# A change to a kernel

A Trainium2 kernel in raw Bass. Each change is traced through the code before it is run; then its result is given, and at the end why.

## The inputs

The reference program's inputs, by name, type and shape:

~~~text
x: float32 [128, 128, 256]
adj: float32 [128, 128]
L0_gnn_Wq: float32 [256, 256]
L0_gnn_bq: float32 [256]
L0_gnn_Wk: float32 [256, 256]
L0_gnn_bk: float32 [256]
L0_gnn_Wv: float32 [256, 256]
L0_gnn_bv: float32 [256]
L0_gnn_Wo: float32 [256, 256]
L0_gnn_bo: float32 [256]
L0_ffn_Wg: float32 [256, 8]
L0_ffn_bg: float32 [8]
L0_ffn_W1: float32 [8, 256, 384]
L0_ffn_b1: float32 [8, 384]
L0_ffn_W2: float32 [8, 384, 256]
L0_ffn_b2: float32 [8, 256]
~~~

## The kernel

This version passes the check below. Parts that the changes do not touch are left out, as marked.

~~~python
from contextlib import ExitStack
import concourse.bass as bass
from concourse import mybir
F32 = mybir.dt.float32
F32R = mybir.dt.float32r
BF16 = mybir.dt.bfloat16
I32 = mybir.dt.int32
U32 = mybir.dt.uint32
ALU = mybir.AluOpType
ACT = mybir.ActivationFunctionType
AX = mybir.AxisListType
P = 128
HEADS = 8
HEAD_DIM = 32
TOP_K = 2
EPS = 1e-5
MASKED = -1000000000.0
# ... lines 18 to 24 stand in the diff
    KB = D // P
    HB = HID // P
# ... lines 27 to 33 stand in the diff
    ctx = ExitStack()
    with ctx:
        def keep(name, shape, dt):
            return ctx.enter_context(nc.sbuf_tensor(name, shape, dt))
        w1 = keep("w1", [P, 2, EXPERTS, KB * HID], F32R)
        w2 = keep("w2", [P, 2, EXPERTS, HB * D], F32R)
        ident = keep("ident", [P, P], F32)
        slots = keep("slots", [P, TOP_K, GRAPHS], F32)
        outputs_at = keep("outputs_at", [P, TOP_K, GRAPHS], I32)
# ... lines 43 to 55 stand in the diff
        RING = 4
        raw = ctx.enter_context(nc.sbuf_tensor("raw", [P, RING, KB * HID], F32))
        loaded = [ctx.enter_context(nc.semaphore(f"w_loaded{k}")) for k in range(RING)]
        split_high = ctx.enter_context(nc.semaphore("w_split_high"))
        split_low = ctx.enter_context(nc.semaphore("w_split_low"))
        ident_zero = ctx.enter_context(nc.semaphore("ident_zero"))
        ident_done = ctx.enter_context(nc.semaphore("ident_done"))
        raw_attn = ctx.enter_context(nc.sbuf_tensor("raw_attn", [P, 4, KB * D], F32))
        attn_loaded = [ctx.enter_context(nc.semaphore(f"attn_loaded{k}")) for k in range(4)]
        q_scaled = ctx.enter_context(nc.semaphore("q_scaled"))
        attn_high = ctx.enter_context(nc.semaphore("attn_high"))
        block = ctx.enter_context(nc.Block())
# ... lines 68 to 71 left out
        def _(sp):
            for k, w in enumerate((Wq, Wk, Wv, Wo)):
                sp.dma_start(raw_attn[:, k, :].rearrange("p (k d) -> p k d", k=KB),
                             w.rearrange("(k p) d -> p k d", p=P)).then_inc(attn_loaded[k], 16)
            for n, (src, _, blocks, _) in enumerate(pieces):
                if n >= RING:
                    sp.wait_ge(split_low, n - RING + 1)
                sp.dma_start(raw[:, n % RING, :].rearrange("p (k h) -> p k h", k=blocks), src).then_inc(
                    loaded[n % RING], 16)
        @block.scalar
        def _(act):
            act.wait_ge(attn_loaded[0], 16)
            act.activation(raw_attn[:, 0, :], raw_attn[:, 0, :], ACT.Copy, scale=SCALE).then_inc(q_scaled, 1)
            act.wait_ge(q_scaled, 1)
            for k in range(4):
                act.wait_ge(attn_loaded[k], 16)
                act.activation(wall[:, HIGH, k], raw_attn[:, k, :].rearrange("p (k d) -> p k d", k=KB),
                               ACT.Copy).then_inc(attn_high, 1)
            for n, (_, dst, _, e) in enumerate(pieces):
                act.wait_ge(loaded[n % RING], 16 * (n // RING + 1))
                act.activation(dst[:, HIGH, e, :], raw[:, n % RING, :], ACT.Copy).then_inc(split_high, 1)
        @block.vector
        def _(dve):
            for k in range(4):
                dve.wait_ge(attn_high, k + 1)
                dve.tensor_tensor(wall[:, LOW, k], raw_attn[:, k, :].rearrange("p (k d) -> p k d", k=KB),
                                  wall[:, HIGH, k], ALU.subtract)
            for n, (_, dst, _, e) in enumerate(pieces):
                dve.wait_ge(split_high, n + 1)
                dve.tensor_tensor(dst[:, LOW, e, :], raw[:, n % RING, :], dst[:, HIGH, e, :],
                                  ALU.subtract).then_inc(split_low, 1)
        @block.gpsimd
        def _(pool):
            pool.memset(ident[:], 0.0).then_inc(ident_zero, 1)
            pool.wait_ge(ident_zero, 1)
# ... lines 107 to 113 stand in the diff
    UNROLL = 8
    CONSTS = 1 + 1 + 2 * KB + 3
    L_STATS, L_NEWTON, L_NORM, L_XT, L_QK, L_V = 4, 6, 7, 8, 10, 11
    L_SPREAD, L_S, L_PT, L_PV, L_OT, L_RES, L_X1 = 12, 13, 14, 15, 16, 16, 17
    L_STATS2, L_NEWTON2, L_NORM2, L_GT, L_TOP, L_BEST, L_RANK, L_SLOT = 18, 20, 21, 22, 23, 24, 25, 25
    L_LAST = L_SLOT + 1
    HEAD_STEPS = -(-L_LAST // UNROLL) * UNROLL
    assert GRAPHS % UNROLL == 0
    with ExitStack() as ctx:
        def sb(name, shape, dt=F32):
            return ctx.enter_context(nc.sbuf_tensor(name, shape, dt))
        def pb(name, shape):
            return ctx.enter_context(nc.psum_tensor(name, shape, F32))
        def sem(name):
            return ctx.enter_context(nc.semaphore(name))
# ... lines 129 to 134 left out
        before = sb("before", [P, P], BF16)
# ... lines 136 to 155 left out
        x1 = sb("x1", [P, 8, D])
# ... lines 157 to 178 left out
        total_ps = ps_o[:, 336:336 + EXPERTS]
        x_loaded = [sem(f"x_loaded{k}") for k in range(8)]
        k_spread = [sem(f"k_spread{k}") for k in range(2)]
# ... lines 182 to 188 stand in the diff
         x1_done, stats2_done, moments2_done, normed2, gT_mm, gT_done, gate_mm, logits_done, top_done,
         chosen_done, either_done, rank_mm, placed, chain_slot, slot_done, newton_step, newton_done) = (sem(n) for n in (
             "const_high const_low const_ready consts_pool chain_pool chain_dve held stats_done moments_done normed "
# ... lines 192 to 195 left out
        def hold(eng, semaphore, count):
            eng.wait_ge(semaphore, count)
            eng.sem_inc(held, 1)
# ... lines 199 to 212 left out
        def newton_run(base, u, lag, newton_lag):
            first = (u - lag) // 2 * 2 + newton_lag
# ... lines 215 to 217 left out
        block = ctx.enter_context(nc.Block())
        @block.sync
        def _(sp):
# ... lines 221 to 228 left out
            def step(base, u, live):
# ... lines 230 to 257 left out
        def _(pe):
            def step(base, u, live):
# ... lines 260 to 349 left out
                if live(L_RANK) and (u - L_RANK) % 2 == 1:
                    pair, pp = pair_of(base, u, L_RANK), (u - L_RANK) // 2 % 2
# ... lines 352 to 386 left out
        def _(act):
# ... lines 388 to 390 left out
            def step(base, u, live):
# ... lines 392 to 446 left out
        def _(dve):
# ... lines 448 to 459 left out
            def step(base, u, live):
# ... lines 461 to 543 left out
                if live(L_BEST) and (u - L_BEST) % 2 == 1:
                    i, pair = graph(base, u, L_BEST), pair_of(base, u, L_BEST)
# ... lines 546 to 555 left out
                    dve.tensor_tensor(either[:, pp], chosen[:, pp, 0], chosen[:, pp, 1],
                                      ALU.add).then_inc(either_done, 1)
                if live(L_TOP):
# ... lines 559 to 562 left out
                    dve.tensor_tensor(logits[:, k, :], gate_ps, bg_all[:],
                                      ALU.add).then_inc(logits_done, 1)
                if live(L_X1):
# ... lines 566 to 570 left out
                    dve.tensor_tensor(x1[:, k, :], ps_vo[:, 1, :], xres[:, k % 2, :], ALU.add).then_inc(x1_done, 1)
# ... lines 572 to 581 left out
                if live(L_SLOT) and (u - L_SLOT) % 2 == 1:
                    i, pair = graph(base, u, L_SLOT), pair_of(base, u, L_SLOT)
                    pp, k = (u - L_SLOT) // 2 % 2, (u - L_SLOT) // 2 % 4
                    if old(base, u, L_SLOT, 8):
                        dve.wait_ge(scattered[k], 16 * 4 * (turns(base, u - 1, L_SLOT, 8) - 1))
                    dve.wait_ge(rank_mm, pair + 1)
# ... lines 588 to 596 stand in the diff
                    dve.wait_ge(chain_slot, 3 * pair + 2)
                    dve.tensor_reduce(slot_f[:, pp], picked[:, pp], AX.X, ALU.add).then_inc(chain_slot, 1)
                    dve.wait_ge(chain_slot, 3 * pair + 3)
                    dve.tensor_copy(slot_i[:, k], slot_f[:, pp]).then_inc(slot_done, 1)
                    dve.tensor_copy(slots[:, :, bass.ds(graph(base, u, L_SLOT + 1), 2)], slot_f[:, pp])
            run(dve, step)
        @block.gpsimd
        def _(pool):
# ... lines 605 to 609 left out
            for e in range(EXPERTS):
                pool.memset(expert_id[:, e:e + 1], float(e)).then_inc(consts_pool, 1)
            pool.wait_ge(const_loaded, 16 * CONSTS)
            ROUND = 14
            def rsqrt(run_before, var, root, shifted, square):
                n = [0]
                def then(instruction):
                    n[0] += 1
                    if n[0] == ROUND:
                        instruction.then_inc(newton_done, 1)
                    else:
                        instruction.then_inc(newton_step, 1)
                        hold(pool, newton_step, run_before * (ROUND - 1) + n[0])
# ... lines 623 to 631 left out
            def step(base, u, live):
                if (live(L_NEWTON) or live(L_NEWTON2)) and u % 2 == 0:
                    norms = slice(0 if live(L_NEWTON) else 1, 2 if live(L_NEWTON2) else 1)
                    if live(L_NEWTON):
                        hold(pool, moments_done, graph(base, u, L_NEWTON) + 2)
                    if live(L_NEWTON2):
                        hold(pool, moments2_done, graph(base, u, L_NEWTON2) + 2)
                    k = (u - L_NEWTON) % 4
                    rsqrt(pair_of(base, u, L_NEWTON), moments[:, norms, k:k + 2, 1], rstd[:, norms, k:k + 2],
                          newton[:, 0, norms, :], newton[:, 1, norms, :])
                if live(L_X1):
                    k = (u - L_X1) % 2
                    pool.wait_ge(xres_loaded[k], 16 * turns(base, u, L_X1, 2))
                    pool.tensor_tensor(xres[:, k, :], xres[:, k, :], bo_all[:], ALU.add).then_inc(xres_biased, 1)
                if live(L_SLOT) and (u - L_SLOT) % 2 == 1:
                    i, pair = graph(base, u, L_SLOT), pair_of(base, u, L_SLOT)
                    k = (u - L_SLOT) // 2 % 4
                    hold(pool, slot_done, pair + 1)
                    for g in range(2):
                        for c in range(TOP_K):
                            pool.indirect_dma_start(
                                rows_dram, bass.IndirectOffsetOnAxis(slot_i[:, k, c, g:g + 1], axis=0),
                                xn2[:, (u - L_SLOT - 1 + g) % 8, :], None).then_inc(scattered[k], 16)
# ... lines 655 to 662 stand in the diff
    GROUP, BITS = UNROLL, 3
# ... lines 664 to 672 stand in the diff
        def pb(name, shape):
            return ctx.enter_context(nc.psum_tensor(name, shape, F32))
        def sem(name):
            return ctx.enter_context(nc.semaphore(name))
        b1_all = sb("b1_all", [P, EXPERTS, HID])
        b2_all = sb("b2_all", [P, EXPERTS, D])
        zeros = sb("zeros", [P, D])
        tile_i = sb("tile_i", [1, ENTRIES], I32)
# ... lines 681 to 698 stand in the diff
        biased = sb("biased", [P, 2, HID])
        hidden = sb("hidden", [P, 2, HID])
        hT = [sb(f"hT{h}", [P, 2, HB, P], F32R) for h in (HIGH, LOW)]
        y = sb("y", [P, 4, D])
        ps_xT = pb("ps_xT", [P, 2, 512])
# ... lines 704 to 724 stand in the diff
            return base * (UNROLL // ring) + ((u - lag) // ring + 1)
        def old(base, u, lag, back):
            return not isinstance(base, int) or tile(base, u, lag) >= back
        block = ctx.enter_context(nc.Block())
        @block.gpsimd
# ... lines 730 to 758 stand in the diff
                        min_val=0, max_val=LAST_ROW)[1]
# ... lines 760 to 771 stand in the diff
                sp.wait_ge(y_stored[k], 16 * (TILES // 4))
        def load_experts(engine, base):
            packed = nc.values_load_multi_w_load_instructions(
                tile_experts[0:1, bass.ds(base, 2)], engines=[engine], min_val=0,
                max_val=2 ** (GROUP * BITS) - 1)[1]
# ... lines 777 to 783 stand in the diff
                    j, buf = tile(base, u, L_F1), (u - L_F1) % 2
                    e = experts_of[GROUP + u - L_F1]
# ... lines 786 to 811 left out
                if live(L_F2):
# ... lines 813 to 817 left out
                    for n, (hb, (a, b)) in enumerate((hb, ab) for hb in range(HB) for ab in PASSES):
                        mm = pe.matmul(ps_y[:, buf, 0:D], hT[a][:, buf, hb, :],
                                       w2[:, b, bass.ds(e, 1), hb * D:(hb + 1) * D],
                                       start=n == 0, stop=n == 3 * HB - 1)
                    mm.then_inc(y_mm, 1)
            experts_of = []
            pe.wait_ge(table_done, 1)
# ... lines 825 to 831 stand in the diff
                        act.wait_ge(h_mm, j - 1)
                    act.wait_ge(xT_mm, j + 1)
                    act.activation(xT[HIGH][:, buf], ps_xT[:, buf, 0:KB * P].rearrange("p (k n) -> p k n", k=KB),
                                   ACT.Copy).then_inc(xT_high, 1)
                if live(L_HT):
                    j, buf = tile(base, u, L_HT), (u - L_HT) % 2
                    if old(base, u, L_HT, 2):
                        act.wait_ge(y_mm, j - 1)
                    act.wait_ge(hT_mm, j + 1)
                    act.activation(hT[HIGH][:, buf], ps_hT[:, buf, 0:HID].rearrange("p (k n) -> p k n", k=HB),
                                   ACT.Copy).then_inc(hT_high, 1)
                if live(L_F1):
                    j, buf = tile(base, u, L_F1), (u - L_F1) % 2
                    if old(base, u, L_F1, 2):
                        act.wait_ge(hT_mm, j - 1)
                    act.wait_ge(h_biased, j + 1)
# ... lines 848 to 895 stand in the diff
                    j, buf = tile(base, u, L_F1), (u - L_F1) % 2
                    e = experts_of[GROUP + u - L_F1]
# ... lines 898 to 900 left out
                    dve.tensor_tensor(biased[:, buf, :].unsqueeze(1), ps_h[:, buf, 0:HID].unsqueeze(1),
                                      b1_all[:, bass.ds(e, 1), :], ALU.add).then_inc(h_biased, 1)
                if live(L_XT):
                    j, buf = tile(base, u, L_XT), (u - L_XT) % 2
                    dve.wait_ge(xT_high, j + 1)
                    dve.tensor_tensor(xT[LOW][:, buf], ps_xT[:, buf, 0:KB * P].rearrange("p (k n) -> p k n", k=KB),
                                      xT[HIGH][:, buf], ALU.subtract).then_inc(xT_low, 1)
                if live(L_HT):
                    j, buf = tile(base, u, L_HT), (u - L_HT) % 2
                    dve.wait_ge(hT_high, j + 1)
                    dve.tensor_tensor(hT[LOW][:, buf], ps_hT[:, buf, 0:HID].rearrange("p (k n) -> p k n", k=HB),
                                      hT[HIGH][:, buf], ALU.subtract).then_inc(hT_low, 1)
                if live(L_F2):
                    j, buf, k = tile(base, u, L_F2), (u - L_F2) % 2, (u - L_F2) % 4
                    e = experts_of[GROUP + u - L_F2]
                    if old(base, u, L_F2, 4):
                        dve.wait_ge(y_stored[k], 16 * (turns(base, u, L_F2, 4) - 1))
# ... lines 918 to 1014 stand in the diff
    import numpy as _np
    import concourse.bacc as _bacc
    from concourse.bass_utils import run_bass_kernel_spmd as _run
    nc = _bacc.Bacc("TRN2", target_bir_lowering=False, num_devices=1)
    arrays, args = {}, []
    for name in _INS:
        a = _np.ascontiguousarray(inputs[name])
        arrays[f"in_{name}"] = a
# ... lines 1023 to 1034 stand in the diff
~~~

## The check

Each version is built for the chip and then run in the instruction-level simulator with its race detector on. The run must end, and the outputs must be finite and agree with the reference within bounds. A version can fail by a data race, a semaphore race, a deadlock, NaN or inf, wrong values, a read of memory that it has not written, or a refusal by the build. The simulator fills memory that was never written with NaN and refuses most reads of bytes that still belong to an earlier tile.

## Change 1, to the kernel above

~~~diff
--- before.py
+++ after.py
@@ -18,7 +18,11 @@
 RSQRT_MAGIC = float(0x5F3759DF)
 PASSES = ((0, 0), (1, 0), (0, 1))
 HIGH, LOW = 0, 1
-def build(nc, x, adj, Wq, bq, Wk, bk, Wv, bv, Wo, bo, Wg, bg, W1, b1, W2, b2, out, x1_dram, rows_dram, expert_dram):
+def tile_counts(graphs, experts):
+    full = graphs // 2 * TOP_K
+    return full + experts, full + experts + full + 2 * experts
+def build(nc, x, adj, Wq, bq, Wk, bk, Wv, bv, Wo, bo, Wg, bg, W1, b1, W2, b2, out, x1_dram, rows_dram,
+          expert_dram0, expert_dram1):
     GRAPHS, N, D = x.shape
     EXPERTS, _, HID = W1.shape
     TOKENS = GRAPHS * N
@@ -27,7 +31,7 @@
     RG = P // HEAD_DIM
     HH = HEADS // RG
     CAP = TOKENS + P
-    TILES = TOKENS * TOP_K // P + EXPERTS
+    FIRST_TILES, TILES = tile_counts(GRAPHS, EXPERTS)
     assert N == P and KB == 2 and HH == 2
     x_rows = x.rearrange("g n d -> (g n) d")
     out_rows = out.rearrange("g n d -> (g n) d")
@@ -43,13 +47,16 @@
         top_scores = keep("top_scores", [P, TOP_K, GRAPHS], F32)
         counts = keep("counts", [P, EXPERTS], F32)
         count_rows = keep("count_rows", [P, EXPERTS], F32)
+        half_counts = keep("half_counts", [P, 2, EXPERTS], F32)
         wall = keep("attn_w", [P, 2, 4, KB, D], F32R)
         setup_weights(nc, Wq, Wk, Wv, Wo, W1, W2, wall, w1, w2, ident, EXPERTS, D, HID)
         attention(nc, x_rows, adj, wall, bq, bk, bv, bo, Wg, bg, ident, slots, top_scores,
-                  counts, count_rows, x1_dram, rows_dram, GRAPHS, D, EXPERTS, CAP)
-        experts(nc, b1, b2, w1, w2, ident, counts, count_rows, slots, outputs_at, rows_dram, expert_dram, EXPERTS, D, HID, CAP,
-                TILES, TOKENS * TOP_K // P)
-        combine(nc, outputs_at, top_scores, x1_dram, expert_dram, out_rows, GRAPHS, D)
+                  counts, count_rows, half_counts, x1_dram, rows_dram, GRAPHS, D, EXPERTS, CAP)
+        with ExitStack() as ends_ctx:
+            sums = Sums(nc, ends_ctx, top_scores, outputs_at, x1_dram, out_rows, D, GRAPHS)
+            experts(nc, b1, b2, w1, w2, ident, count_rows, half_counts, slots, outputs_at, rows_dram,
+                    (expert_dram0, expert_dram1), sums, GRAPHS, EXPERTS, D, HID, CAP, FIRST_TILES, TILES)
+            last_sums(nc, sums, expert_dram1, GRAPHS)
 def setup_weights(nc, Wq, Wk, Wv, Wo, W1, W2, wall, w1, w2, ident, EXPERTS, D, HID):
     KB, HB = D // P, HID // P
     with ExitStack() as ctx:
@@ -107,7 +114,7 @@
             pool.affine_select(out=ident[:], in_=ident[:], compare_op=ALU.not_equal, fill=1.0, base=0,
                                pattern=[[-1, P]], channel_multiplier=1).then_inc(ident_done, 1)
 def attention(nc, x_rows, adj, wall, bq, bk, bv, bo, Wg, bg, ident, slots, top_scores,
-              counts, count_rows, x1_dram, rows_dram, GRAPHS, D, EXPERTS, CAP):
+              counts, count_rows, half_counts, x1_dram, rows_dram, GRAPHS, D, EXPERTS, CAP):
     KB, RG, HH = D // P, P // HEAD_DIM, HEADS * HEAD_DIM // P
     VW = HEAD_DIM + 1
     SCALE = float(HEAD_DIM) ** -0.5
@@ -182,7 +189,7 @@
         xres_loaded = [sem(f"xres_loaded{k}") for k in range(2)]
         x1_stored = [sem(f"x1_stored{k}") for k in range(8)]
         scattered = [sem(f"scattered{k}") for k in range(4)]
-        const_loaded, zero_stored = sem("const_loaded"), sem("zero_stored")
+        const_loaded, counted = sem("const_loaded"), sem("counted")
         (const_high, const_low, const_ready, consts_pool, chain_pool, chain_dve, held, stats_done, moments_done, normed,
          xT_mm, xT_high, xT_low, qk_mm, qk_high, qk_low, v_mm, v_done, s_mm, max_done, exp_done,
          pT_mm, pT_done, pv_mm, denom_done, o_done, oT_mm, oT_high, oT_low, proj_mm, xres_biased,
@@ -588,9 +595,11 @@
                     dve.tensor_tensor(place[:, pp], rank_ps,
                                       count_rows[:].unsqueeze(1).broadcast_to([P, 2, EXPERTS]),
                                       ALU.add).then_inc(placed, 1)
-                    dve.tensor_tensor(counts[:], total_ps, counts[:], ALU.add)
+                    dve.tensor_tensor(counts[:], total_ps, counts[:], ALU.add).then_inc(counted, 1)
                     dve.wait_ge(placed, 2 * pair + 1)
                     dve.tensor_tensor(count_rows[:], total_ps, count_rows[:], ALU.add).then_inc(placed, 1)
+                    dve.wait_ge(counted, pair + 1)
+                    dve.tensor_copy(half_counts[:, bass.ds(pair // (GRAPHS // 4), 1), :], counts[:].unsqueeze(1))
                     for c in range(TOP_K):
                         dve.tensor_tensor(picked[:, pp, c], chosen[:, pp, c], place[:, pp],
                                           ALU.mult).then_inc(chain_slot, 1)
@@ -655,8 +664,8 @@
             run(pool, step)
             for k in range(4):
                 pool.wait_ge(scattered[k], 64 * (GRAPHS // 8))
-def experts(nc, b1, b2, w1, w2, ident, counts, count_rows, slots, outputs_at, rows_dram, expert_dram, EXPERTS, D, HID, CAP,
-            TILES, FEWEST_TILES):
+def experts(nc, b1, b2, w1, w2, ident, count_rows, half_counts, slots, outputs_at, rows_dram, expert_drams, sums,
+            GRAPHS, EXPERTS, D, HID, CAP, FIRST_TILES, TILES):
     KB, HB = D // P, HID // P
     UNROLL = 8
     L_XT, L_F1, L_HT, L_F2, L_STORE = 3, 4, 5, 6, 7
@@ -664,9 +673,11 @@
     GROUPS = TILES // GROUP + 2
     ENTRIES = GROUPS * GROUP
     assert EXPERTS <= 2 ** BITS and GROUP * BITS <= 24 and L_F2 <= GROUP
-    LAST_ROW = EXPERTS * CAP + (TILES - FEWEST_TILES - 1) * P
+    SPARE = 2 * EXPERTS
+    LAST_ROW = EXPERTS * CAP + (SPARE - 1) * P
+    FIRST = FIRST_TILES + GROUP
     HEAD_STEPS = -(-L_STORE // UNROLL) * UNROLL
-    assert TILES % UNROLL == 0
+    assert TILES % UNROLL == 0 and FIRST_TILES % UNROLL == 0
     with ExitStack() as ctx:
         def sb(name, shape, dt=F32):
             return ctx.enter_context(nc.sbuf_tensor(name, shape, dt))
@@ -681,18 +692,21 @@
         tile_f = sb("tile_f", [1, ENTRIES])
         past = sb("past", [1, ENTRIES])
         tile_expert_f = sb("tile_expert_f", [1, ENTRIES])
-        tile_first = sb("tile_first", [1, ENTRIES])
         tile_row_f = sb("tile_row_f", [1, ENTRIES])
         place_value = sb("place_value", [1, GROUPS, GROUP])
         packed_f = sb("packed_f", [1, GROUPS])
         tile_experts = sb("tile_experts", [1, GROUPS], I32)
         tile_row = sb("tile_row", [1, ENTRIES], I32)
-        count_i = sb("count_i", [P, EXPERTS], I32)
-        tiles_of = sb("tiles_of", [P, EXPERTS])
-        jump = sb("jump", [P, EXPERTS])
+        padded_counts = sb("padded_counts", [P, 3, EXPERTS])
+        count_i = sb("count_i", [P, 3, EXPERTS], I32)
+        tiles_end = sb("tiles_end", [P, 2, EXPERTS])
+        tiles_start = sb("tiles_start", [P, EXPERTS + 1])
+        tiles_of = sb("tiles_of", [P, 2, EXPERTS])
+        gap = sb("gap", [P, 2, EXPERTS])
+        skipped = sb("skipped", [P, 1])
         closer = sb("closer", list(slots.shape))
         moved_slots = sb("moved_slots", list(slots.shape))
-        tiles_upto = sb("tiles_upto", [1, EXPERTS])
+        tiles_upto = sb("tiles_upto", [1, 2, EXPERTS])
         pad_row = sb("pad_row", [1, EXPERTS], I32)
         rows = sb("rows", [P, 4, D])
         xT = [sb(f"rowsT{h}", [P, 2, KB, P], F32R) for h in (HIGH, LOW)]
@@ -704,21 +718,39 @@
         ps_h = pb("ps_h", [P, 2, 512])
         ps_hT = pb("ps_hT", [P, 2, 512])
         ps_y = pb("ps_y", [P, 2, 512])
-        bias_loaded, padded = sem("bias_loaded"), sem("padded")
+        bias_loaded, padded, pad_done, gap_done = sem("bias_loaded"), sem("padded"), sem("pad_done"), sem("gap_done")
         rows_loaded = [sem(f"rows_loaded{k}") for k in range(4)]
         y_stored = [sem(f"y_stored{k}") for k in range(4)]
         (tile_iota, zeros_done, moved, table_step, table_done, xT_mm, xT_high, xT_low, h_mm, h_biased, gelu_done,
          hT_mm, hT_high, hT_low, y_mm, y_done) = (sem("e_" + n) for n in (
              "tile_iota zeros_done moved table_step table_done xT_mm xT_high xT_low h_mm h_biased gelu_done "
              "hT_mm hT_high hT_low y_mm y_done").split())
+        STORES_SECOND = FIRST_TILES // UNROLL
+        SUMS_FROM = STORES_SECOND + 1
+        SUMS_TO = SUMS_FROM + GRAPHS // 2 // sums.UNROLL
+        TURNS = TILES // UNROLL
+        assert L_STORE < UNROLL and SUMS_TO < TURNS
         def run(eng, step):
-            for t in range(HEAD_STEPS):
-                step(t // UNROLL, t % UNROLL, lambda lag: t >= lag)
-            with eng.Fori(HEAD_STEPS // UNROLL, TILES // UNROLL) as base:
+            always = lambda lag: True
+            def alone(turn):
                 for u in range(UNROLL):
-                    step(base, u, lambda lag: True)
-            for t in range(TILES, TILES + L_STORE + 1):
-                step(t // UNROLL, t % UNROLL, lambda lag: t - lag < TILES)
+                    t = turn * UNROLL + u
+                    step(turn, u, lambda lag: lag <= t < lag + TILES, int(t - L_STORE >= FIRST_TILES))
+            def turns_from(first, end, half):
+                with eng.Fori(first, end) as base:
+                    for u in range(UNROLL):
+                        step(base, u, always, half, first == SUMS_FROM + 1)
+            alone(0)
+            turns_from(1, STORES_SECOND, 0)
+            alone(STORES_SECOND)
+            for u in range(UNROLL):
+                step(SUMS_FROM, u, always, 1, True)
+            turns_from(SUMS_FROM + 1, SUMS_TO, 1)
+            for turn in range(SUMS_TO, TURNS + 1):
+                alone(turn)
+        def sum_turn(base, u):
+            turn = base - SUMS_FROM
+            return turn * sums.UNROLL + u // 2, turn, u // 2
         def tile(base, u, lag):
             return base * UNROLL + (u - lag)
         def turns(base, u, lag, ring):
@@ -730,29 +762,46 @@
         def _(pool):
             pool.iota(tile_i[:], pattern=[[1, ENTRIES]], base=-GROUP, channel_multiplier=0).then_inc(tile_iota, 1)
             pool.memset(zeros[:], 0.0).then_inc(zeros_done, 1)
-            pool.wait_ge(table_done, 1)
+            pool.wait_ge(gap_done, 1)
+            H = GRAPHS // 2
+            halves = (slice(0, H), slice(H, GRAPHS))
+            pool.tensor_scalar(moved_slots[:, :, halves[0]], slots[:, :, halves[0]], 0.0, None, ALU.add).then_inc(moved, 1)
+            pool.tensor_scalar(moved_slots[:, :, halves[1]], slots[:, :, halves[1]], skipped[:, 0:1], None,
+                               ALU.subtract).then_inc(moved, 1)
             for e in range(1, EXPERTS):
                 if e > 1:
-                    pool.wait_ge(moved, 2 * e - 2)
-                pool.tensor_scalar(closer[:], slots[:], float(e * CAP), jump[:, e - 1:e], ALU.is_ge,
-                                   ALU.mult).then_inc(moved, 1)
-                pool.wait_ge(moved, 2 * e - 1)
-                pool.tensor_tensor(moved_slots[:], (slots if e == 1 else moved_slots)[:], closer[:],
-                                   ALU.add).then_inc(moved, 1)
-            pool.wait_ge(moved, 2 * EXPERTS - 2)
+                    pool.wait_ge(moved, 4 * e - 2)
+                for half, graphs in enumerate(halves):
+                    pool.tensor_scalar(closer[:, :, graphs], slots[:, :, graphs], float(e * CAP),
+                                       gap[:, half, e - 1:e], ALU.is_ge, ALU.mult).then_inc(moved, 1)
+                pool.wait_ge(moved, 4 * e)
+                for half, graphs in enumerate(halves):
+                    pool.tensor_tensor(moved_slots[:, :, graphs], moved_slots[:, :, graphs], closer[:, :, graphs],
+                                       ALU.subtract).then_inc(moved, 1)
+            pool.wait_ge(moved, 4 * EXPERTS - 2)
             pool.tensor_copy(outputs_at[:], moved_slots[:]).then_inc(moved, 1)
+            pool.wait_ge(moved, 4 * EXPERTS - 1)
+            for k in range(4):
+                pool.wait_ge(y_stored[k], 16 * (FIRST_TILES // 4))
+            for k in range(sums.UNROLL):
+                sums.gather(pool, k, k, expert_drams[0], False)
+            with pool.Fori(1, GRAPHS // 2 // sums.UNROLL) as turn:
+                for k in range(sums.UNROLL):
+                    sums.gather(pool, turn * sums.UNROLL + k, k, expert_drams[0], True)
         @block.sync
         def _(sp):
             sp.wait_ge(zeros_done, 1)
-            for n in range(TILES - FEWEST_TILES):
+            for n in range(SPARE):
                 at = EXPERTS * CAP + n * P
                 sp.dma_start(rows_dram[at:at + P, :], zeros[:]).then_inc(padded, 16)
+            sp.wait_ge(pad_done, 1)
+            fill = nc.values_load_multi_w_load_instructions(
+                pad_row[0:1, :], engines=[mybir.EngineType.SP], min_val=0, max_val=EXPERTS * CAP - P)[1]
+            for e in range(EXPERTS):
+                sp.dma_start(rows_dram[bass.ds(fill[e], P), :], zeros[:]).then_inc(padded, 16)
             sp.wait_ge(table_done, 1)
-            for e in range(EXPERTS):
-                at = sp.value_load(pad_row[0:1, e:e + 1], min_val=e * CAP, max_val=(e + 1) * CAP - P)
-                sp.dma_start(rows_dram[bass.ds(at, P), :], zeros[:]).then_inc(padded, 16)
-            sp.wait_ge(padded, 16 * (TILES - FEWEST_TILES + EXPERTS))
-            def step(base, u, live):
+            sp.wait_ge(padded, 16 * (SPARE + EXPERTS))
+            def step(base, u, live, half, summing=False):
                 if u == 0:
                     starts[:] = nc.values_load_multi_w_load_instructions(
                         tile_row[0:1, bass.ds(base * UNROLL + GROUP, UNROLL)], engines=[mybir.EngineType.SP],
@@ -760,12 +809,19 @@
                 if live(L_STORE):
                     j, k = tile(base, u, L_STORE), (u - L_STORE) % 4
                     sp.wait_ge(y_done, j + 1)
-                    sp.dma_start(expert_dram[bass.ds(j * P, P), :], y[:, k, :]).then_inc(y_stored[k], 16)
+                    sp.dma_start(expert_drams[half][bass.ds((j - half * FIRST_TILES) * P, P), :],
+                                 y[:, k, :]).then_inc(y_stored[k], 16)
                 if live(0):
                     j, k = tile(base, u, 0), u % 4
                     if old(base, u, 0, 4):
                         sp.wait_ge(xT_mm, j - 3)
                     sp.dma_start(rows[:, k, :], rows_dram[bass.ds(starts[u], P), :]).then_inc(rows_loaded[k], 16)
+                if summing and u % 2 == 0:
+                    g, turn, k = sum_turn(base, u)
+                    again = not isinstance(base, int)
+                    if again:
+                        sums.store(sp, g - sums.UNROLL, k)
+                    sums.load(sp, g, k, again)
             starts = []
             run(sp, step)
             for k in range(4):
@@ -777,7 +833,7 @@
             return [number // 2 ** (BITS * n) % 2 ** BITS for number in packed for n in range(GROUP)]
         @block.tensor
         def _(pe):
-            def step(base, u, live):
+            def step(base, u, live, half, summing=False):
                 if u == 0:
                     experts_of[:] = load_experts(mybir.EngineType.PE, base)
                 if live(L_F1):
@@ -825,7 +881,7 @@
             run(pe, step)
         @block.scalar
         def _(act):
-            def step(base, u, live):
+            def step(base, u, live, half, summing=False):
                 if live(L_XT):
                     j, buf = tile(base, u, L_XT), (u - L_XT) % 2
                     if old(base, u, L_XT, 2):
@@ -848,48 +904,67 @@
                     act.activation(hidden[:, buf, :], biased[:, buf, :], ACT.Gelu).then_inc(gelu_done, 1)
             act.dma_start(b1_all[:], b1.partition_broadcast(P)).then_inc(bias_loaded, 16)
             act.dma_start(b2_all[:], b2.partition_broadcast(P)).then_inc(bias_loaded, 16)
+            sums.exp_of_gates(act)
             run(act, step)
         @block.vector
         def _(dve):
             n = [0]
-            def then(instruction):
-                instruction.then_inc(table_step, 1)
-                n[0] += 1
+            def then(*instructions):
+                for instruction in instructions:
+                    instruction.then_inc(table_step, 1)
+                n[0] += len(instructions)
                 dve.wait_ge(table_step, n[0])
-            for g in range(GROUP):
-                then(dve.memset(place_value[:, :, g:g + 1], float(2 ** (BITS * g))))
+            then(dve.tensor_copy(pad_row[:], count_rows[0:1, :]),
+                 dve.tensor_scalar(padded_counts[:, 0:2, :], half_counts[:], float(P - 1), None, ALU.add),
+                 dve.tensor_copy(padded_counts[:, 2, :], half_counts[:, 0, :]),
+                 dve.memset(tiles_start[:], 0.0),
+                 dve.memset(tile_expert_f[:], 0.0),
+                 *[dve.memset(place_value[:, :, g:g + 1], float(2 ** (BITS * g))) for g in range(GROUP)])
+            dve.sem_inc(pad_done, 1)
+            then(dve.tensor_copy(count_i[:], padded_counts[:]))
+            then(dve.tensor_scalar(count_i[:], count_i[:], 7, None, ALU.logical_shift_right))
+            then(dve.tensor_copy(tiles_end[:], count_i[:, 0:2, :]),
+                 dve.tensor_copy(tiles_start[:, 0:EXPERTS], count_i[:, 2, :]))
+            then(dve.tensor_copy(tiles_of[:, 0, :], tiles_end[:, 0, :]),
+                 dve.tensor_tensor(tiles_of[:, 1, :], tiles_end[:, 1, :], tiles_start[:, 0:EXPERTS], ALU.subtract),
+                 dve.tensor_copy(gap[:, 0, :], tiles_end[:, 0, :]),
+                 dve.tensor_tensor(gap[:, 1, :], tiles_end[:, 1, :], tiles_start[:, 1:EXPERTS + 1], ALU.subtract),
+                 dve.tensor_scalar(skipped[:], tiles_start[:, 0:1], float(P), None, ALU.mult))
+            then(dve.tensor_scalar(gap[:], gap[:], -float(P), float(CAP), ALU.mult, ALU.add),
+                 dve.tensor_copy(tiles_upto[:, 0, :], tiles_of[0:1, 0, :]),
+                 dve.tensor_scalar(tiles_upto[:, 1, :], tiles_of[0:1, 1, :], 0.0, None, ALU.add),
+                 dve.tensor_scalar(tiles_upto[:, 1, 0:1], tiles_of[0:1, 1, 0:1], float(FIRST_TILES), None, ALU.add))
+            dve.sem_inc(gap_done, 1)
+            for e in range(1, EXPERTS):
+                then(dve.tensor_tensor(tiles_upto[:, :, e:e + 1], tiles_upto[:, :, e - 1:e], tiles_of[0:1, :, e:e + 1],
+                                       ALU.add))
             dve.wait_ge(tile_iota, 1)
             then(dve.tensor_copy(tile_f[:], tile_i[:]))
-            then(dve.tensor_copy(pad_row[:], count_rows[0:1, :]))
-            then(dve.tensor_scalar(tiles_of[:], counts[:], float(P - 1), None, ALU.add))
-            then(dve.tensor_copy(count_i[:], tiles_of[:]))
-            then(dve.tensor_scalar(count_i[:], count_i[:], 7, None, ALU.logical_shift_right))
-            then(dve.tensor_copy(tiles_of[:], count_i[:]))
-            then(dve.tensor_scalar(jump[:], tiles_of[:], float(P), -float(CAP), ALU.mult, ALU.add))
-            then(dve.tensor_copy(tiles_upto[:], tiles_of[0:1, :]))
-            for e in range(1, EXPERTS):
-                then(dve.tensor_tensor(tiles_upto[:, e:e + 1], tiles_upto[:, e - 1:e], tiles_of[0:1, e:e + 1], ALU.add))
-            then(dve.memset(tile_expert_f[:], 0.0))
-            then(dve.memset(tile_first[:], 0.0))
+            parts = (slice(0, FIRST), slice(FIRST, ENTRIES))
+            then(dve.tensor_scalar(tile_row_f[:, parts[0]], tile_f[:, parts[0]], float(P), None, ALU.mult),
+                 dve.tensor_scalar(tile_row_f[:, parts[1]], tile_f[:, parts[1]], -float(FIRST_TILES), float(P),
+                                   ALU.add, ALU.mult))
+            then(dve.tensor_scalar(tile_row_f[:, parts[1]], tile_row_f[:, parts[1]], skipped[0:1, 0:1], None, ALU.add))
             for e in range(EXPERTS):
-                then(dve.tensor_scalar(past[:], tile_f[:], tiles_upto[:, e:e + 1], None, ALU.is_ge))
-                then(dve.tensor_tensor(tile_expert_f[:], tile_expert_f[:], past[:], ALU.add))
-                then(dve.scalar_tensor_tensor(out=tile_first[:], in0=past[:], scalar=tiles_of[0:1, e:e + 1],
-                                              in1=tile_first[:], op0=ALU.mult, op1=ALU.add))
-            then(dve.tensor_tensor(tile_f[:], tile_f[:], tile_first[:], ALU.subtract))
-            then(dve.tensor_scalar(tile_f[:], tile_f[:], float(P), None, ALU.mult))
-            then(dve.scalar_tensor_tensor(out=tile_row_f[:], in0=tile_expert_f[:], scalar=float(CAP),
-                                          in1=tile_f[:], op0=ALU.mult, op1=ALU.add))
-            then(dve.tensor_scalar(tile_row_f[:], tile_row_f[:], 0.0, float(LAST_ROW), ALU.max, ALU.min))
-            then(dve.tensor_copy(tile_row[:], tile_row_f[:]))
-            then(dve.tensor_scalar(tile_expert_f[:], tile_expert_f[:], float(EXPERTS - 1), None, ALU.min))
-            then(dve.tensor_tensor(place_value[:], place_value[:], tile_expert_f[:].rearrange("o (g n) -> o g n", n=GROUP),
-                                   ALU.mult))
+                then(*[dve.tensor_scalar(past[:, part], tile_f[:, part], tiles_upto[:, half, e:e + 1],
+                                         gap[0:1, half, e:e + 1], ALU.is_ge, ALU.mult)
+                       for half, part in enumerate(parts)],
+                     *[dve.scalar_tensor_tensor(out=tile_expert_f[:, part], in0=tile_f[:, part],
+                                                scalar=tiles_upto[:, half, e:e + 1], in1=tile_expert_f[:, part],
+                                                op0=ALU.is_ge, op1=ALU.add)
+                       for half, part in enumerate(parts)])
+                then(dve.tensor_tensor(tile_row_f[:], tile_row_f[:], past[:], ALU.add))
+            then(dve.tensor_scalar(tile_row_f[:], tile_row_f[:], 0.0, float(LAST_ROW), ALU.max, ALU.min),
+                 dve.tensor_scalar(tile_expert_f[:], tile_expert_f[:], float(EXPERTS - 1), None, ALU.min))
+            then(dve.tensor_copy(tile_row[:], tile_row_f[:]),
+                 dve.tensor_tensor(place_value[:], place_value[:],
+                                   tile_expert_f[:].rearrange("o (g n) -> o g n", n=GROUP), ALU.mult))
             then(dve.tensor_reduce(packed_f[:], place_value[:], AX.X, ALU.add))
             dve.tensor_copy(tile_experts[:], packed_f[:]).then_inc(table_done, 1)
+            sums.make_gates(dve)
             dve.wait_ge(table_done, 1)
             dve.wait_ge(bias_loaded, 32)
-            def step(base, u, live):
+            def step(base, u, live, half, summing=False):
                 if u == 0:
                     experts_of[:] = load_experts(mybir.EngineType.DVE, base)
                 if live(L_F1):
@@ -918,97 +993,100 @@
                     dve.wait_ge(y_mm, j + 1)
                     dve.tensor_tensor(y[:, k, :].unsqueeze(1), ps_y[:, buf, 0:D].unsqueeze(1),
                                       b2_all[:, bass.ds(e, 1), :], ALU.add).then_inc(y_done, 1)
+                if summing and u % 2 == 1:
+                    g, turn, k = sum_turn(base, u)
+                    sums.add(dve, g, turn, k, not isinstance(base, int))
             experts_of = []
             run(dve, step)
-def combine(nc, outputs_at, top_scores, x1_dram, expert_dram, out_rows, GRAPHS, D):
+class Sums:
     UNROLL = 4
-    with ExitStack() as ctx:
+    def __init__(self, nc, ctx, top_scores, outputs_at, x1_dram, out_rows, D, GRAPHS):
         def sb(name, shape, dt=F32):
             return ctx.enter_context(nc.sbuf_tensor(name, shape, dt))
         def sem(name):
             return ctx.enter_context(nc.semaphore(name))
-        gates = sb("gates", [P, TOP_K, GRAPHS])
-        gate_sum = sb("gate_sum", [P, GRAPHS])
-        index = sb("index", [P, 4, TOP_K], I32)
-        x1 = sb("c_x1", [P, 4, D])
-        y = sb("c_y", [P, 4, TOP_K, D])
-        part = sb("part", [P, 4, D])
-        total = sb("total", [P, 4, D])
-        x1_loaded = [sem(f"c_x1_loaded{k}") for k in range(4)]
-        y_gathered = [sem(f"c_y_gathered{k}") for k in range(4)]
-        out_stored = [sem(f"out_stored{k}") for k in range(4)]
-        gate_step, gate_exp, gates_done, index_done, part_done, total_done, held = (sem("c_" + n) for n in (
-            "gate_step gate_exp gates_done index_done part_done total_done held").split())
-        block = ctx.enter_context(nc.Block())
+        self.top_scores, self.outputs_at, self.x1_dram, self.out_rows = top_scores, outputs_at, x1_dram, out_rows
+        ring = self.UNROLL
+        self.gates = sb("gates", [P, TOP_K, GRAPHS])
+        self.gate_sum = sb("gate_sum", [P, GRAPHS])
+        self.index = sb("index", [P, ring, TOP_K], I32)
+        self.x1 = sb("c_x1", [P, ring, D])
+        self.y = sb("c_y", [P, ring, TOP_K, D])
+        self.part = sb("part", [P, ring, D])
+        self.total = sb("total", [P, ring, D])
+        self.x1_loaded = [sem(f"c_x1_loaded{k}") for k in range(ring)]
+        self.y_gathered = [sem(f"c_y_gathered{k}") for k in range(ring)]
+        self.out_stored = [sem(f"out_stored{k}") for k in range(ring)]
+        (self.gate_step, self.gate_exp, self.gates_done, self.index_done, self.part_done, self.total_done,
+         self.held) = (sem("c_" + n) for n in (
+             "gate_step gate_exp gates_done index_done part_done total_done held").split())
+    def load(self, sp, i, k, again):
+        if again:
+            sp.wait_ge(self.part_done, i - (self.UNROLL - 1))
+        sp.dma_start(self.x1[:, k, :], self.x1_dram[bass.ds(i * P, P), :]).then_inc(self.x1_loaded[k], 16)
+    def store(self, sp, i, k):
+        sp.wait_ge(self.total_done, i + 1)
+        sp.dma_start(self.out_rows[bass.ds(i * P, P), :], self.total[:, k, :]).then_inc(self.out_stored[k], 16)
+    def gather(self, pool, i, k, expert_dram, again):
+        if again:
+            pool.wait_ge(self.total_done, i - (self.UNROLL - 1))
+            pool.sem_inc(self.held, 1)
+        pool.tensor_copy(self.index[:, k, :].unsqueeze(2), self.outputs_at[:, :, bass.ds(i, 1)]).then_inc(
+            self.index_done, 1)
+        pool.wait_ge(self.index_done, i + 1)
+        pool.sem_inc(self.held, 1)
+        for c in range(TOP_K):
+            pool.indirect_dma_start(self.y[:, k, c, :], None, expert_dram,
+                                    bass.IndirectOffsetOnAxis(self.index[:, k, c:c + 1], axis=0)).then_inc(
+                                        self.y_gathered[k], 16)
+    def exp_of_gates(self, act):
+        act.wait_ge(self.gate_step, 1)
+        act.activation(self.gates[:, 1, :], self.gate_sum[:], ACT.Exp).then_inc(self.gate_exp, 1)
+    def make_gates(self, dve):
+        gates, gate_sum, top_scores = self.gates, self.gate_sum, self.top_scores
+        dve.tensor_tensor(gate_sum[:], top_scores[:, 1, :], top_scores[:, 0, :], ALU.subtract).then_inc(self.gate_step, 1)
+        dve.wait_ge(self.gate_exp, 1)
+        dve.tensor_scalar(gate_sum[:], gates[:, 1, :], 1.0, None, ALU.add).then_inc(self.gate_step, 1)
+        dve.wait_ge(self.gate_step, 2)
+        dve.reciprocal(gates[:, 0, :], gate_sum[:]).then_inc(self.gate_step, 1)
+        dve.wait_ge(self.gate_step, 3)
+        dve.tensor_tensor(gates[:, 1, :], gates[:, 1, :], gates[:, 0, :], ALU.mult).then_inc(self.gates_done, 1)
+        dve.wait_ge(self.gates_done, 1)
+    def add(self, dve, i, turn, k, again):
+        if again:
+            dve.wait_ge(self.out_stored[k], turn * 16)
+        dve.wait_ge(self.x1_loaded[k], turn * 16 + 16)
+        dve.wait_ge(self.y_gathered[k], turn * 32 + 32)
+        dve.scalar_tensor_tensor(out=self.part[:, k, :], in0=self.y[:, k, 0, :], scalar=self.gates[:, 0, bass.ds(i, 1)],
+                                 in1=self.x1[:, k, :], op0=ALU.mult, op1=ALU.add).then_inc(self.part_done, 1)
+        dve.wait_ge(self.part_done, i + 1)
+        dve.scalar_tensor_tensor(out=self.total[:, k, :], in0=self.y[:, k, 1, :],
+                                 scalar=self.gates[:, 1, bass.ds(i, 1)], in1=self.part[:, k, :], op0=ALU.mult,
+                                 op1=ALU.add).then_inc(self.total_done, 1)
+def last_sums(nc, sums, expert_dram, GRAPHS):
+    RING = sums.UNROLL
+    FIRST, TURNS = GRAPHS // 2 // RING, GRAPHS // RING
+    with nc.Block() as block:
         @block.sync
         def _(sp):
-            def load(i, k, again):
-                if again:
-                    sp.wait_ge(part_done, i - 3)
-                sp.dma_start(x1[:, k, :], x1_dram[bass.ds(i * P, P), :]).then_inc(x1_loaded[k], 16)
-            def store(i, k):
-                sp.wait_ge(total_done, i + 1)
-                sp.dma_start(out_rows[bass.ds(i * P, P), :], total[:, k, :]).then_inc(out_stored[k], 16)
-            for i in range(4):
-                load(i, i, False)
-            with sp.Fori(1, GRAPHS // UNROLL) as base:
-                for u in range(UNROLL):
-                    store(base * UNROLL + (u - UNROLL), u)
-                    load(base * UNROLL + u, u, True)
-            for i in range(GRAPHS - 4, GRAPHS):
-                store(i, i % 4)
-            for k in range(4):
-                sp.wait_ge(out_stored[k], 16 * (GRAPHS // 4))
+            with sp.Fori(FIRST, TURNS) as turn:
+                for k in range(RING):
+                    sums.store(sp, turn * RING + (k - RING), k)
+                    sums.load(sp, turn * RING + k, k, True)
+            for i in range(GRAPHS - RING, GRAPHS):
+                sums.store(sp, i, i % RING)
+            for k in range(RING):
+                sp.wait_ge(sums.out_stored[k], 16 * TURNS)
         @block.gpsimd
         def _(pool):
-            def gather(base, u, again):
-                i = base * UNROLL + u
-                if again:
-                    pool.wait_ge(total_done, i - 3)
-                    pool.sem_inc(held, 1)
-                pool.tensor_copy(index[:, u, :].unsqueeze(2), outputs_at[:, :, bass.ds(i, 1)]).then_inc(index_done, 1)
-                pool.wait_ge(index_done, i + 1)
-                pool.sem_inc(held, 1)
-                for c in range(TOP_K):
-                    pool.indirect_dma_start(y[:, u, c, :], None, expert_dram,
-                                            bass.IndirectOffsetOnAxis(index[:, u, c:c + 1], axis=0)).then_inc(
-                                                y_gathered[u], 16)
-            for u in range(4):
-                gather(0, u, False)
-            with pool.Fori(1, GRAPHS // UNROLL) as base:
-                for u in range(UNROLL):
-                    gather(base, u, True)
-        @block.scalar
-        def _(act):
-            act.wait_ge(gate_step, 1)
-            act.activation(gates[:, 1, :], gate_sum[:], ACT.Exp).then_inc(gate_exp, 1)
+            with pool.Fori(FIRST, TURNS) as turn:
+                for k in range(RING):
+                    sums.gather(pool, turn * RING + k, k, expert_dram, True)
         @block.vector
         def _(dve):
-            dve.tensor_tensor(gate_sum[:], top_scores[:, 1, :], top_scores[:, 0, :], ALU.subtract).then_inc(gate_step, 1)
-            dve.wait_ge(gate_exp, 1)
-            dve.tensor_scalar(gate_sum[:], gates[:, 1, :], 1.0, None, ALU.add).then_inc(gate_step, 1)
-            dve.wait_ge(gate_step, 2)
-            dve.reciprocal(gates[:, 0, :], gate_sum[:]).then_inc(gate_step, 1)
-            dve.wait_ge(gate_step, 3)
-            dve.tensor_tensor(gates[:, 1, :], gates[:, 1, :], gates[:, 0, :], ALU.mult).then_inc(gates_done, 1)
-            dve.wait_ge(gates_done, 1)
-            def add(base, u, again):
-                i = base * UNROLL + u
-                n = base
-                if again:
-                    dve.wait_ge(out_stored[u], n * 16)
-                dve.wait_ge(x1_loaded[u], n * 16 + 16)
-                dve.wait_ge(y_gathered[u], n * 32 + 32)
-                dve.scalar_tensor_tensor(out=part[:, u, :], in0=y[:, u, 0, :], scalar=gates[:, 0, bass.ds(i, 1)],
-                                         in1=x1[:, u, :], op0=ALU.mult, op1=ALU.add).then_inc(part_done, 1)
-                dve.wait_ge(part_done, i + 1)
-                dve.scalar_tensor_tensor(out=total[:, u, :], in0=y[:, u, 1, :], scalar=gates[:, 1, bass.ds(i, 1)],
-                                         in1=part[:, u, :], op0=ALU.mult, op1=ALU.add).then_inc(total_done, 1)
-            for u in range(4):
-                add(0, u, False)
-            with dve.Fori(1, GRAPHS // UNROLL) as base:
-                for u in range(UNROLL):
-                    add(base, u, True)
+            with dve.Fori(FIRST, TURNS) as turn:
+                for k in range(RING):
+                    sums.add(dve, turn * RING + k, turn, k, True)
 _INS = ["x", "adj", "L0_gnn_Wq", "L0_gnn_bq", "L0_gnn_Wk", "L0_gnn_bk", "L0_gnn_Wv", "L0_gnn_bv", "L0_gnn_Wo",
         "L0_gnn_bo", "L0_ffn_Wg", "L0_ffn_bg", "L0_ffn_W1", "L0_ffn_b1", "L0_ffn_W2", "L0_ffn_b2"]
 def kernel(**inputs):
@@ -1023,12 +1101,13 @@
         args.append(nc.dram_tensor(f"in_{name}", a.shape, mybir.dt.from_np(a.dtype), kind="ExternalInput").ap())
     graphs, n, d = inputs["x"].shape
     n_experts = inputs["L0_ffn_W1"].shape[0]
-    table = n_experts * (graphs * n + P) + n_experts * P
+    table = n_experts * (graphs * n + P) + 2 * n_experts * P
     args.append(nc.dram_tensor("out_x", (graphs, n, d), F32, kind="ExternalOutput").ap())
     args.append(nc.dram_tensor("x1_dram", (graphs * n, d), F32, kind="Internal").ap())
     args.append(nc.dram_tensor("rows_dram", (table, d), F32, kind="Internal").ap())
-    tiles = graphs * n * TOP_K // P + n_experts
-    args.append(nc.dram_tensor("expert_dram", (tiles * P, d), F32, kind="Internal").ap())
+    first_tiles, tiles = tile_counts(graphs, n_experts)
+    for half, count in enumerate((first_tiles, tiles - first_tiles)):
+        args.append(nc.dram_tensor(f"expert_dram{half}", (count * P, d), F32, kind="Internal").ap())
     build(nc, *args)
     r = _run(nc, [arrays], core_ids=[0])
     return r.results[0]["out_x"]
~~~

### Trace

1. Hunks in order.
 - `tile_counts`: FIRST_TILES = G+E, TILES = 2G+3E.
 - `build`: new `half_counts`; `Sums` is opened around `experts`; `combine` becomes `last_sums`.
 - Attention: `zero_stored` becomes `counted`; DVE copies `counts` into `half_counts`.
 - `experts`: SPARE = 2E, LAST_ROW, new small tables, `pad_done`, `gap_done`, and a `run` with three kinds of turn.
 - Pool: `moved_slots` per half, then gathers. SP: pads early, stores to one of two DRAM tables, sums. ACT: `exp_of_gates`. DVE: table rebuilt in batches, sums.
 - `Sums`, `last_sums`; DRAM sizes.

2. Sizes. Both the old and new asserts ask for multiples of 8. `assert GRAPHS % UNROLL == 0` with old TILES = 2G+E forces E to be a multiple of 8, and BITS = 3 caps it at 8, so E = 8. Take G = 64: FIRST_TILES 72, TILES 152, TURNS 19, STORES_SECOND 9, SUMS_FROM 10, SUMS_TO 18. `SUMS_TO < TURNS` holds. In general SUMS_TO = G/4+2 and TURNS = G/4+3.

3. `half_counts`. Pair p writes plane p // 16: pairs 0..15 plane 0, pairs 16..31 plane 1. The last write of each plane leaves the running total after that half. Is `counts` stale in the copy? `counts` increments `counted` and `dve.wait_ge(counted, pair + 1)` precedes the copy. The next write of `counts` comes a pair later on the same queue, with the `chain_slot` waits on later instructions between. The consumer is in a later block.

4. Are the tile bounds enough? First half: sum of ceil(h0/128) ≤ G+E. Second half: ceil(total/128) − floor(h0/128) summed is at most G+2E, which is TILES − FIRST_TILES. Unused tiles: at most E and 2E, and the spare area holds 2E blocks. LAST_ROW + P = E·CAP + 2E·P, exactly `table`.

5. Row formula. In the first half, tile j in expert e gets 128j plus the sum of gap[0,e'] with gap = CAP − 128·end: e·CAP plus 128 times the local tile. In the second, 128(j−72) + 128·start0 + Σ(CAP − 128(end − start of the next expert)) telescopes to e·CAP + 128·start_e + 128·local. `tiles_start` has E+1 columns zeroed by `memset`, so the last gap ends at the spare area. Entry index is tile + 8, and FIRST = 80 splits at tile 72. `tiles_upto[:, 1, 0]` carries +72, so the comparison with absolute `tile_f` is right.

6. Moved slots use the same gaps with the opposite sign, minus `skipped` for half 1, giving rows relative to `expert_dram1`. Semaphore `moved`: two initial writes give 2; e=1 closers give 4, wait 4, subtracts give 6; e=2 waits 6, then 8, then 10; e=7 ends at 30 = 4E−2. The copy gives 31 = 4E−1, which is waited. All counts meet.

7. DVE batches: does a member read what another member of its batch writes? Batch 1 writes disjoint tiles; the `place_value` columns are disjoint. `tiles_start[:, 0:EXPERTS]` is overwritten two waits after its memset. `gap[:]` is changed after a wait, and `tiles_upto` only reads `tiles_of`. In the expert loop, `past` and `tile_expert_f` are separate, and `tile_row_f` reads `past` only after the wait.

8. One pair in a batch overlaps: `tiles_upto[:, 1, :]` by `tensor_scalar` +0.0, then `tiles_upto[:, 1, 0:1]` by `tensor_scalar` +72. It is a write after write on one engine. The Trainium skill calls the VectorE queue strict FIFO and says the next op does not start until the pipe empties (the DRAIN), though it warns that this is not a fence for a read after write. Both instructions are the same kind, start at partition 0 and write through one pipe, so the second lands last. No reader comes before the `table_step` wait. A detector that demands a semaphore for such a pair would object; nothing printed says so. This stays a small risk.

9. Signals. `dve.sem_inc(pad_done, 1)` and `gap_done` follow `wait_ge(table_step, n)` in the same stream, so the producers have completed. SP reads `pad_row` after `pad_done`. Pool reads `gap` and `skipped` after `gap_done`, and neither is written again. Pads total 16·(16+8), waited before any row load; each pad starts at the end of its expert's rows inside CAP = TOKENS+P, so it meets neither scattered rows nor the next expert.

10. `run` by hand. Turn 0 static, turns 1..8 looped with t−7 ≤ 64 < 72, half 0. Turn 9 static: t=78 stores tile 71 in half 0, t=79 stores tile 72 in half 1. Turn 10 is unrolled with sums 0..3. Turns 11..17 loop with sums 4..31. Turns 18 and 19 are static; t=158 stores tile 151. At turn 19 the row table reads entries 160..167 of 168, and experts 19..20 of 21. The `half` offset 72 keeps DRAM indices at 0 to 79.

11. Gather against store. Pool waits `y_stored[k] >= 16 * (FIRST_TILES // 4)` = 288, i.e. 18 stores per slot: tiles 0..71. Could a 19th store's partial increments stand in? DVE refills `y[:, k]` only after `y_stored[k]` reaches the full earlier count, and the store follows `y_done`, so one store per slot is in flight. Tiles from 72 go to another DRAM tensor.

12. Deadlock question. SP at step s waits `y_done` for tile s−7, produced by DVE at step s−1. DVE at odd u waits the x1 load issued by SP at u−1, and the gather. Pool's first gathers need stores issued in turn 9, before DVE's first sum in turn 10. Gather i waits `total_done` i−3, eight steps back. `out_stored[k] >= 16` at turn 1 is met by SP's store of sum g−4 one step earlier. ACT's Exp waits DVE's first gate step, which depends on no ACT work. No cycle.

13. Handover. The experts loop has stored sums up to 27; `last_sums` starts with turn 8: store 28..31, load 32..35. `x1_loaded` waits 144, `y_gathered` 288, `out_stored` 128, all continuing counts. The final wait 16·16 matches. `expert_dram1` is complete because SP ends `experts` with `y_stored[k] >= 16 * (TILES // 4)` before the next block.

14. Ring reuse: `index[:, k]` and `y[:, k]` are rewritten after `total_done` of the earlier sum; `x1` after `part_done`; `total` after `out_stored`. Each is closed by its wait.

15. Operands: pointer scalars are fp32 [P,1] or [1,1], two in one `tensor_scalar` share fp32, as the Trainium skill requires. No PSUM operand on Pool. Expression `pair // (GRAPHS // 4)` on a loop register resembles the existing `number // 2 ** ...`.

16. Space: `Sums` adds about 20 KiB beside `experts` (x1 4, y 8, part 4, total 4). The total is not summed here; this is the main open risk together with hidden uses of `zero_stored`.

17. Weighing: indices, counts and orders all close. The riskiest new access is Pool's gather from `expert_drams[0]` while stores continue, closed by the 288 wait on `y_stored[k]`. Residual doubt lies in SBUF space and the same-engine overlap of step 8. The forecast is a pass.

Verdict before the run: it passes the check (chance of passing: 78 in 100).

### Result

The version failed with a data race.

~~~text
RaceCondition: Single-core race (core 0)
WRITE(tiles_upto) without proper synchronization with prior op WRITE(tiles_upto) which is DVE instruction #5235, but this WRITE is only synchronized with DVE instructions through #5232.
Prior Instruction I-16913 : DVE TensorScalarPtr out=[dt.float32@tiles_upto_set+8:[[16, 1], [1, 8]]] in=[dt.float32@tiles_of_set+8:[[16, 1], [1, 8]], 0] op0=AluOpType.add reverse0=False op1=AluOpType.bypass reverse1=False apply_transpose=False is_tensor_scalar_addr=False is_scalar_tensor_tensor=False is_tensor_tensor_scan=False negate_second_output=False  update:S[e_table_step]++1
Current Instruction I-16914 : DVE TensorScalarPtr out=[dt.float32@tiles_upto_set+8:[[16, 1], [1, 1]]] in=[dt.float32@tiles_of_set+8:[[16, 1], [1, 1]], 136] op0=AluOpType.add reverse0=False op1=AluOpType.bypass reverse1=False apply_transpose=False is_tensor_scalar_addr=False is_scalar_tensor_tensor=False is_tensor_tensor_scan=False negate_second_output=False  update:S[e_table_step]++1
~~~

## Trying a fix

Step 8 found this pair and dismissed it. Prior I-16913, DVE #5235, writes eight columns of `tiles_upto` at +8; current I-16914 rewrites column 0 with 136, synchronized only through #5232. Queue order supplies no completion wait, so the batched writes need disjoint columns.

~~~diff
--- before.py
+++ after.py
@@ -933,5 +933,5 @@
             then(dve.tensor_scalar(gap[:], gap[:], -float(P), float(CAP), ALU.mult, ALU.add),
                  dve.tensor_copy(tiles_upto[:, 0, :], tiles_of[0:1, 0, :]),
-                 dve.tensor_scalar(tiles_upto[:, 1, :], tiles_of[0:1, 1, :], 0.0, None, ALU.add),
+                 dve.tensor_copy(tiles_upto[:, 1, 1:EXPERTS], tiles_of[0:1, 1, 1:EXPERTS]),
                  dve.tensor_scalar(tiles_upto[:, 1, 0:1], tiles_of[0:1, 1, 0:1], float(FIRST_TILES), None, ALU.add))
             dve.sem_inc(gap_done, 1)
~~~

The copy now covers columns 1 to 7 and the biased write alone covers column 0, so the values stay the same and the two writes share no bytes. The batch still has four instructions, so every `table_step` count holds. The other printed batches have disjoint outputs and read nothing written in the same batch. Remaining risk lies behind this early stop: the overlapped gathers, sums and looped turns have probably not run yet. Chance of passing: 79 in 100.

The patched version passed the check.

The patched version passes the check; it was not run on a chip. The patch cures the fault: the copy and the biased write no longer share a column, no wait is added, and the batch keeps its four instructions. No overlap and no part of the change is given up. The copy to columns 1 to 7 is redundant, because the loop over `e` writes each of them before reading it.

## Why change 1 failed

The deciding rule comes from the race message: the checker wants a wait or an explicit drain between two overlapping writes even when VectorE issues both in order. `then` now takes several instructions and calls `dve.wait_ge(table_step, n[0])` only after the last, so nothing inside a batch supplies that wait. Before the change, `then` took one instruction and waited after each.

Chip harm is unclear (not run): the Trainium skill on VectorE measures stale reads after a write without a wait, which is not the case of two overlapping writes.

The trace in hindsight. Step 8 went wrong. It found the exact pair, then left it as "a small risk" on the strength of "so the second lands last" and "nothing printed says so". Step 17's "orders all close" is false for the same reason. Step 8 relied on FIFO order and the DRAIN, although that VectorE page adds that a next op that is not held starts earlier.

Printed code pointed the other way. The old `then` waited after every single instruction. In attention, `dve.wait_ge(placed, 2 * pair + 1)` stands between a read of `count_rows` and its rewrite on the same engine.

Step 7 asked whether a batch member reads what another writes, and compared writes with writes only in the first batch, so it did not catch this pair. Its "two waits" after the memset of `tiles_start` are three, which is harmless.

The G = 64 taken in step 2 was an example. The printed immediate 136 gives 128 graphs with eight experts, hence 280 tiles and 35 turns; the argument is unchanged. Step 16's two open doubts, SBUF space and hidden uses of `zero_stored`, are settled by the patched version, which builds and passes.

To carry over. When single-instruction waits are merged into one wait per batch, compare every pair in the batch for overlapping writes as well as reads. Under this race detector, program order on VectorE does not order two overlapping writes.
